# A change to a kernel

A Trainium2 kernel in Tile for eight cores. Each change is traced through the code before it is run; then its result is given, and at the end why.

## The inputs

From the reference program:

~~~python
kernel_name = 'mk_flamingo_gated_d2_seqx_r4_683667'
~~~

The reference program's inputs, by name, type and shape, before any split over the cores:

~~~text
x: bfloat16 [8, 256, 256]
ctx_1024: bfloat16 [8, 256, 256]
g_xattn: bfloat16 [2]
g_ffn: bfloat16 [2]
L0_ffn_gate_w: bfloat16 [32, 256]
L0_ffn_gate_bias: bfloat16 [32]
L0_ffn_w_gate: bfloat16 [32, 128, 256]
L0_ffn_w_up: bfloat16 [32, 128, 256]
L0_ffn_w_down: bfloat16 [32, 256, 128]
L0_ffn_sh_gate: bfloat16 [256, 256]
L0_ffn_sh_up: bfloat16 [256, 256]
L0_ffn_sh_down: bfloat16 [256, 256]
L1_xattn_Wq: bfloat16 [256, 256]
L1_xattn_bq: bfloat16 [256]
L1_xattn_Wk: bfloat16 [256, 256]
L1_xattn_bk: bfloat16 [256]
L1_xattn_Wv: bfloat16 [256, 256]
L1_xattn_bv: bfloat16 [256]
L1_xattn_Wo: bfloat16 [256, 256]
L1_xattn_bo: bfloat16 [256]
L1_ffn_gate_w: bfloat16 [2, 256]
L1_ffn_w1: bfloat16 [2, 256, 1024]
L1_ffn_b1: bfloat16 [2, 1024]
L1_ffn_w2: bfloat16 [2, 1024, 256]
L1_ffn_b2: bfloat16 [2, 256]
L1_ffn_sw1: bfloat16 [256, 1024]
L1_ffn_sb1: bfloat16 [1024]
L1_ffn_sw2: bfloat16 [1024, 256]
L1_ffn_sb2: bfloat16 [256]
~~~

## The kernel

This version passes the check below.

~~~python
import numpy as np
import ml_dtypes
from concourse import mybir, bass
BF = mybir.dt.bfloat16
F32 = mybir.dt.float32
ACTF = mybir.ActivationFunctionType
ALU = mybir.AluOpType
AX = mybir.AxisListType
NEG = -1.0e30
I32 = mybir.dt.int32
RSQ_MAGIC = float(0x5F3759DF - (1 << 22))
GROUPS = [list(range(8))]
def input_shard_spec():
    r = ("core_a", "core_b", "hbm")
    return {
        "x": (r, None, None),
        "ctx_1024": (r, None, None),
        "L0_ffn_w_gate": (r, None, None),
        "L0_ffn_w_up": (r, None, None),
        "L0_ffn_w_down": (r, None, None),
    }
def _constants():
    i = np.arange(128)
    ident = np.eye(128)
    d = i[None, :] - i[:, None]
    t0 = np.where(d >= 0, 0.9 ** np.clip(d, 0, None), 0.0)
    t1 = 0.9 ** (d + 128.0)
    b = lambda a: a.astype(np.float32).astype(ml_dtypes.bfloat16)
    t0h, t1h = b(t0), b(t1)
    t0l, t1l = b(t0 - t0h.astype(np.float64)), b(t1 - t1h.astype(np.float64))
    k = np.arange(192)
    m0 = np.where(np.abs(i[:, None] - k[None]) <= 64, 0.0, NEG)
    m1 = np.where(np.abs(64 + i[:, None] - k[None]) <= 64, 0.0, NEG)
    mt = np.where(np.abs(d) <= 64, 0.0, NEG)
    j = np.arange(64)
    mb = np.concatenate([np.where(j[:, None] <= j[None], 0.0, NEG), np.where(j[None] <= j[:, None], 0.0, NEG)], 0)
    parts = [t0h, t0l, t1h, t1l, ident, m0, m1, mt, mb]
    out = np.concatenate([b(np.asarray(p, dtype=np.float32)) for p in parts], 1)
    offs, o = [], 0
    for p in parts:
        offs.append((o, o + p.shape[1]))
        o += p.shape[1]
    return out, offs
def kernel(tc, ins, outs):
    ET = mybir.EngineType
    with tc.manual_schedule(engines={ET.PE, ET.Activation, ET.DVE, ET.SP}):
        _body(tc, ins, outs)
def _body(tc, ins, outs):
    nc = tc.nc
    V, S, P, T, D = nc.vector, nc.scalar, nc.gpsimd, nc.tensor, nc.sync
    out = outs[0]
    cst_np, offs = _constants()
    cst_d = nc.inline_tensor(cst_np, name="cst")
    with (
        tc.sbuf_pool(name="keep", bufs=1) as kp,
        tc.sbuf_pool(name="work", bufs=2) as wp,
        tc.sbuf_pool(name="moe", bufs=6) as mp,
        tc.psum_pool(name="psg", bufs=3) as pg,
        tc.psum_pool(name="psa", bufs=4) as pa,
        tc.psum_pool(name="pso", bufs=1) as po,
    ):
        def gbank(dt=F32, name="g"):
            return pg.tile([128, 512 if dt == F32 else 1024], dt, name=name, tag="g")
        def abank(dt=F32, name="a"):
            return pa.tile([128, 512 if dt == F32 else 1024], dt, name=name, tag="a")
        def obank(dt=F32, name="o"):
            return po.tile([128, 512 if dt == F32 else 1024], dt, name=name, tag="o")
        def K(shape, dt, name):
            return kp.tile(shape, dt, name=name)
        def cp(eng, o, i):
            if eng is S:
                S.copy(o, i)
            else:
                eng.tensor_copy(o, i)
        def mm(o, l, r, start, stop):
            T.matmul(o, l, r, start=start, stop=stop, skip_group_check=True)
        x_sb = K([128, 2, 256], BF, "x_sb")
        c_sb = K([128, 2, 256], BF, "c_sb")
        cst = K([128, cst_np.shape[1]], BF, "cst_sb")
        gw = K([32, 256], BF, "gw")
        nT = offs[4][1]
        D.dma_start(out=x_sb[:], in_=ins["x"][0].rearrange("(a p) f -> p a f", p=128))
        D.dma_start(out=c_sb[:], in_=ins["ctx_1024"][0].rearrange("(a p) f -> p a f", p=128))
        D.dma_start(out=cst[:, 0:nT], in_=cst_d[:, 0:nT])
        C = [cst[:, a:b] for a, b in offs]
        t0h, t0l, t1h, t1l, ident, mS0, mS1, mT, mB = C
        gts = K([128, 4], F32, "gts")
        graw = K([128, 4], BF, "graw")
        P.dma_start(out=graw[:, 0:2], in_=ins["g_xattn"][:].partition_broadcast(128))
        P.dma_start(out=graw[:, 2:4], in_=ins["g_ffn"][:].partition_broadcast(128))
        gbias = K([128, 32], BF, "gbias")
        P.dma_start(out=gbias[:], in_=ins["L0_ffn_gate_bias"][:].partition_broadcast(128))
        D.dma_start(out=gw[:], in_=ins["L0_ffn_gate_w"][:, :])
        weg = K([128, 4, 256], BF, "weg")
        weu = K([128, 4, 256], BF, "weu")
        wed = K([128, 4, 256], BF, "wed")
        D.dma_start(out=weg[:], in_=ins["L0_ffn_w_gate"].rearrange("e i h -> i e h"))
        D.dma_start(out=weu[:], in_=ins["L0_ffn_w_up"].rearrange("e i h -> i e h"))
        D.dma_start(out=wed[:], in_=ins["L0_ffn_w_down"].rearrange("e (p a) i -> p e (a i)", a=2))
        shg = K([128, 2, 256], BF, "shg")
        shu = K([128, 2, 256], BF, "shu")
        shd = K([128, 2, 256], BF, "shd")
        wk = K([128, 2, 256], BF, "wk")
        wv = K([128, 2, 256], BF, "wv")
        wq = K([128, 2, 256], BF, "wq")
        wo = K([128, 2, 256], BF, "wo")
        for t_, n_ in ((shg, "L0_ffn_sh_gate"), (shu, "L0_ffn_sh_up"), (shd, "L0_ffn_sh_down"),
                       (wk, "L1_xattn_Wk"), (wv, "L1_xattn_Wv"), (wq, "L1_xattn_Wq"), (wo, "L1_xattn_Wo")):
            D.dma_start(out=t_[:], in_=ins[n_].rearrange("(a p) f -> p a f", p=128))
        brow = K([8, 4, 32], BF, "brow")
        P.memset(brow[:].rearrange("r j d -> r (j d)"), 0.0)
        D.dma_start(out=brow[0:4, :, 0:16], in_=ins["L1_xattn_bq"].rearrange("(s j d) -> s j d", s=4, j=4))
        D.dma_start(out=brow[4:8, :, 0:16], in_=ins["L1_xattn_bk"].rearrange("(s j d) -> s j d", s=4, j=4))
        bvo = K([1, 2, 256], BF, "bvo")
        D.dma_start(out=bvo[0:1, 0, :], in_=ins["L1_xattn_bv"][:].unsqueeze(0))
        D.dma_start(out=bvo[0:1, 1, :], in_=ins["L1_xattn_bo"][:].unsqueeze(0))
        D.dma_start(out=cst[:, nT:], in_=cst_d[:, nT:])
        gw1b = K([128, 2, 256], BF, "gw1b")
        D.dma_start(out=gw1b[:].rearrange("p a f -> p (a f)"), in_=ins["L1_ffn_gate_w"].rearrange("a f -> (a f)").partition_broadcast(128))
        ones = K([128, 512], BF, "ones")
        V.memset(ones[:], 1.0)
        identf = K([128, 128], F32, "identf")
        wkT = K([128, 2, 4, 4, 32], BF, "wkT")
        wqT = K([128, 2, 4, 4, 32], BF, "wqT")
        vv = K([128, 2, 16, 17], BF, "vv")
        mpad = K([128, 2, 4, 128], BF, "mpad")
        P.tensor_copy(identf[:], ident)
        P.memset(wkT[:].rearrange("p c s j d -> p (c s j d)"), 0.0)
        P.memset(wqT[:].rearrange("p c s j d -> p (c s j d)"), 0.0)
        P.memset(vv[:].rearrange("p a h d -> p (a h d)"), 1.0)
        P.memset(mpad[:].rearrange("p a s c -> p (a s c)"), 0.0)
        w1 = K([128, 3, 2, 1024], BF, "w1")
        w2 = K([128, 24, 256], BF, "w2")
        b1r = K([24, 128], BF, "b1r")
        b2r = K([3, 256], BF, "b2r")
        def load_ffn(gate, first):
            if first:
                D.dma_start(out=b1r[0:16, :], in_=ins["L1_ffn_b1"].rearrange("e (k p) -> (e k) p", p=128))
                D.dma_start(out=b1r[16:24, :], in_=ins["L1_ffn_sb1"].rearrange("(k p) -> k p", p=128))
                D.dma_start(out=b2r[0:2, :], in_=ins["L1_ffn_b2"][:, :])
                D.dma_start(out=b2r[2:3, :], in_=ins["L1_ffn_sb2"][:].unsqueeze(0))
            for e in ((2,) if first else (0, 1)):
                P.tensor_copy(w1[0:1, e, 0, 0:1], gate)
                P.tensor_copy(w2[0:1, 8 * e, 0:1], gate)
                w1d = ins["L1_ffn_sw1"] if e == 2 else ins["L1_ffn_w1"][e]
                w2d = ins["L1_ffn_sw2"] if e == 2 else ins["L1_ffn_w2"][e]
                D.dma_start(out=w1[:, e], in_=w1d.rearrange("(c p) h -> p c h", p=128))
                D.dma_start(out=w2[:, 8 * e:8 * e + 8], in_=w2d.rearrange("(k p) f -> p k f", p=128))
        def rsqrt(rs, var, name):
            vh = wp.tile([128, 1], F32, name="vh_" + name)
            na = wp.tile([128, 1], F32, name="na_" + name)
            V.tensor_scalar(vh[:], var, 1e-5, 0.5, ALU.add, ALU.mult)
            yield
            V.tensor_scalar(rs.bitcast(I32), vh[:].bitcast(I32), -0.5, RSQ_MAGIC, ALU.mult, ALU.add)
            yield
            for _ in range(2):
                V.scalar_tensor_tensor(na[:], rs, vh[:], rs, ALU.mult, ALU.mult)
                yield
                V.scalar_tensor_tensor(rs, na[:], 1.5, rs, ALU.subtract, ALU.mult)
                yield
        def rsqrt_act(rs, var):
            S.activation(rs, var, ACTF.Ln, bias=eps[:])
            S.activation(rs, rs, ACTF.Exp, scale=-0.5)
        def run(g, n=1000):
            for _ in range(n):
                if next(g, "end") == "end":
                    return False
            return True
        def robin(*gs):
            gs = list(gs)
            while gs:
                gs = [g for g in gs if run(g, 1)]
        eps = K([128, 1], F32, "eps")
        V.memset(eps[:], 1e-5)
        wps = obank(name="warm")
        for _ in range(5):
            mm(wps[:], ones[:, 0:128], ones[:], True, True)
        csq = K([128, 2, 256], F32, "csq")
        chi = K([128, 2, 256], BF, "chi")
        clo = K([128, 2, 256], BF, "clo")
        for a in range(2):
            S.activation(csq[:, a, :], c_sb[:, a, :], ACTF.Square)
        S.activation(gts[:], graw[:], ACTF.Tanh)
        tgx0, tgx1, tgf0, tgf1 = (gts[:, k:k + 1] for k in range(4))
        x1 = K([128, 2, 256], F32, "x1")
        hln = K([128, 2, 256], F32, "hln")
        hhi = K([128, 2, 2, 128], BF, "hhi")
        hlo = K([128, 2, 2, 128], BF, "hlo")
        mva = K([128, 2, 2], F32, "mv_a")
        rsa = K([128, 2], F32, "rs_a")
        Rps = [abank(name="Rps"), abank(name="Rps")]
        def xstats(tt):
            st = wp.tile([128, 6], F32, name="st_a")
            V.bn_stats(st[:], x_sb[:, tt, :])
            yield
            V.bn_aggr(mva[:, tt, :], st[:])
            yield
            rs = rsa[:, tt:tt + 1]
            yield from rsqrt(rs, mva[:, tt, 1:2], "a")
            V.tensor_tensor(rs, rs, tgx0, ALU.mult)
            yield
        def csplit():
            for a in range(2):
                yield
                V.tensor_tensor(chi[:, a, :], c_sb[:, a, :], c_sb[:, a, :], ALU.mult)
            for a in range(2):
                yield
                V.tensor_tensor(clo[:, a, :], csq[:, a, :], chi[:, a, :], ALU.subtract)
        robin(xstats(0), xstats(1), csplit())
        for n, (m, c_) in enumerate(((t0h, chi), (t0l, chi), (t0h, clo))):
            mm(Rps[0][:, 0:256], m, c_[:, 0, :], n == 0, n == 2)
        for n, (m, c_, a) in enumerate(((t1h, chi, 0), (t1l, chi, 0), (t0h, chi, 1), (t0l, chi, 1), (t1h, clo, 0), (t0h, clo, 1))):
            mm(Rps[1][:, 0:256], m, c_[:, a, :], n == 0, n == 5)
        def ln0(tt):
            if tt:
                yield
                yield
            tmp = wp.tile([128, 256], F32, name="tmpA")
            V.scalar_tensor_tensor(tmp[:], x_sb[:, tt, :], mva[:, tt, 0:1], Rps[tt][:, 0:256], ALU.subtract, ALU.mult)
            yield
            V.scalar_tensor_tensor(x1[:, tt, :], tmp[:], rsa[:, tt:tt + 1], x_sb[:, tt, :], ALU.mult, ALU.add)
            yield
            st = wp.tile([128, 6], F32, name="st_b")
            mv = wp.tile([128, 2], F32, name="mv_b")
            rs = wp.tile([128, 1], F32, name="rs_b")
            V.bn_stats(st[:], x1[:, tt, :])
            yield
            V.bn_aggr(mv[:], st[:])
            yield
            yield from rsqrt(rs[:], mv[:, 1:2], "b")
            V.tensor_scalar(hln[:, tt, :], x1[:, tt, :], mv[:, 0:1], rs[:], ALU.subtract, ALU.mult)
        robin(ln0(0), ln0(1))
        gwT = K([128, 2, 32], BF, "gwT")
        ps = obank(BF, name="gwtp")
        for c in range(2):
            T.transpose(ps[:, c * 32:(c + 1) * 32], gw[:, c * 128:(c + 1) * 128], ident[:32, :32])
        S.copy(gwT[:].rearrange("p c e -> p (c e)"), ps[:, 0:64])
        shgT = K([128, 2, 256], BF, "shgT")
        shuT = K([128, 2, 256], BF, "shuT")
        shdT = K([128, 2, 256], BF, "shdT")
        wvT = K([128, 2, 256], BF, "wvT")
        woT = K([128, 2, 256], BF, "woT")
        wegT = K([128, 4, 2, 128], BF, "wegT")
        weuT = K([128, 4, 2, 128], BF, "weuT")
        wedT = K([128, 4, 256], BF, "wedT")
        def e_t(src, dst, e2, eng, bk):
            ps = bk(BF, name="wtp")
            for ee in range(2):
                for c in range(2):
                    T.transpose(ps[:, (ee * 2 + c) * 128:(ee * 2 + c + 1) * 128], src[:, e2 * 2 + ee, c * 128:(c + 1) * 128], ident)
            cp(eng, dst[:, e2 * 2:e2 * 2 + 2].rearrange("p e c i -> p (e c i)"), ps[:, 0:512])
        def d_t(e2, eng, bk):
            ps = bk(BF, name="wtp")
            for ee in range(2):
                for a in range(2):
                    T.transpose(ps[:, (ee * 2 + a) * 128:(ee * 2 + a + 1) * 128], wed[:, e2 * 2 + ee, a * 128:(a + 1) * 128], ident)
            for ee in range(2):
                cp(eng, wedT[:, e2 * 2 + ee, :].rearrange("i (p a) -> i a p", a=2), ps[:, ee * 256:(ee + 1) * 256].rearrange("i (a p) -> i a p", a=2))
        def sq_t(src, dst, eng, bk):
            ps = bk(BF, name="wtp")
            for c in range(2):
                for o in range(2):
                    T.transpose(ps[:, c * 256 + o * 128:c * 256 + (o + 1) * 128], src[:, o, c * 128:(c + 1) * 128], ident)
            cp(eng, dst[:].rearrange("p c o -> p (c o)"), ps[:, 0:512])
        def sq_tp(src, dst, scale, bk):
            ps = bk(BF, name="wtp")
            for c in range(2):
                for o in range(2):
                    T.transpose(ps[:, c * 256 + o * 128:c * 256 + (o + 1) * 128], src[:, o, c * 128:(c + 1) * 128], ident)
            for c in range(2):
                S.activation(dst[:, c, :, :, 0:16], ps[:, c * 256:(c + 1) * 256].rearrange("p (s j d) -> p s j d", s=4, j=4), ACTF.Copy, scale=scale)
        e_t(weg, wegT, 0, S, gbank)
        e_t(weg, wegT, 1, S, gbank)
        e_t(weu, weuT, 0, S, gbank)
        e_t(weu, weuT, 1, S, gbank)
        def h_t(tt):
            tps = abank(name="tps")
            for c in range(2):
                T.transpose(tps[:, c * 128:(c + 1) * 128], hln[:, tt, c * 128:(c + 1) * 128], identf[:])
            S.copy(hhi[:, tt].rearrange("p c t -> p (c t)"), tps[:, 0:256])
            V.tensor_tensor(hlo[:, tt].rearrange("p c t -> p (c t)"), tps[:, 0:256], hhi[:, tt].rearrange("p c t -> p (c t)"), ALU.subtract)
        d_t(0, S, gbank)
        d_t(1, S, gbank)
        sq_t(shg, shgT, S, gbank)
        h_t(0)
        sq_t(shu, shuT, S, gbank)
        sq_t(shd, shdT, S, gbank)
        h_t(1)
        every = K([128, 2, 8, 2, 128], BF, "every")
        with tc.collective(replica_groups=GROUPS, shared_outs=[every[:]], sems=2) as cc:
            incs = [cc.remote_dma_broadcast_einops(
                every[:, tt].rearrange("p r c t -> p r (c t)"), hhi[:, tt].rearrange("p c t -> p (c t)"),
                remote_sem=cc.sems[tt], repeat="R p f -> S p R f") for tt in range(2)]
            for tt in range(2):
                cc.wait_inc(cc.sems[tt], incs[tt], acquire=[every[:, tt]])
        lg = obank(name="lg")
        n = 0
        for tt in range(2):
            for c in range(2):
                for hh in (hhi, hlo):
                    mm(lg[:, tt * 32:(tt + 1) * 32], hh[:, tt, c, :], gwT[:, c, :], n == 0, n == 7)
                    n += 1
        ex = wp.tile([128, 2, 32], F32, name="ex")
        S.activation(ex[:].rearrange("p a e -> p (a e)"), lg[:, 0:64], ACTF.Exp, scale=-1.0)
        S.preload_act_table_set("silu_and_others")
        load_ffn(every[0:1, 1, 7, 1, 0:1], True)
        comb = K([128, 2, 32], F32, "comb")
        def router():
            sc0 = wp.tile([128, 2, 32], F32, name="sc0")
            V.tensor_scalar(ex[:], ex[:], 1.0, None, ALU.add)
            yield
            V.reciprocal(sc0[:], ex[:])
            yield
            sc = wp.tile([128, 2, 32], F32, name="sc")
            V.tensor_tensor(sc[:], sc0[:], gbias[:].unsqueeze(1).to_broadcast([128, 2, 32]), ALU.add)
            yield
            s4 = sc[:].rearrange("p a (g k) -> p (a g) k", k=4)
            mx = wp.tile([128, 16, 2], F32, name="mx")
            mn = wp.tile([128, 16, 2], F32, name="mn")
            V.tensor_tensor(mx[:], s4[:, :, 0:2], s4[:, :, 2:4], ALU.max)
            V.tensor_tensor(mn[:], s4[:, :, 0:2], s4[:, :, 2:4], ALU.min)
            yield
            t1_ = wp.tile([128, 16], F32, name="t1_")
            t2_ = wp.tile([128, 16], F32, name="t2_")
            t3_ = wp.tile([128, 16], F32, name="t3_")
            V.tensor_tensor(t1_[:], mx[:, :, 0], mx[:, :, 1], ALU.max)
            V.tensor_tensor(t2_[:], mx[:, :, 0], mx[:, :, 1], ALU.min)
            V.tensor_tensor(t3_[:], mn[:, :, 0], mn[:, :, 1], ALU.max)
            yield
            V.tensor_tensor(t2_[:], t2_[:], t3_[:], ALU.max)
            yield
            gsx = wp.tile([128, 2, 12], F32, name="gsx")
            V.memset(gsx[:, :, 8:12], 1.0e30)
            V.tensor_tensor(gsx[:, :, 0:8], t1_[:].rearrange("p (a g) -> p a g", a=2), t2_[:].rearrange("p (a g) -> p a g", a=2), ALU.add)
            yield
            def pick(tt):
                v8 = wp.tile([128, 8], F32, name="v8")
                rep = wp.tile([128, 12], F32, name="rep")
                V.max(v8[:], gsx[:, tt, :])
                yield
                V.match_replace(rep[:], v8[:], gsx[:, tt, :], NEG)
                yield
                msk = wp.tile([128, 8, 4], F32, name="msk")
                V.scalar_tensor_tensor(msk[:], rep[:, 0:8].unsqueeze(2).to_broadcast([128, 8, 4]), NEG, sc[:, tt, :].rearrange("p (g k) -> p g k", k=4), ALU.is_equal, ALU.mult)
                yield
                mskf = msk[:].rearrange("p g k -> p (g k)")
                w8 = wp.tile([128, 8], F32, name="w8")
                rep2 = wp.tile([128, 32], F32, name="rep2")
                V.max(w8[:], mskf)
                yield
                V.match_replace(rep2[:], w8[:], mskf, NEG)
                yield
                ssum = wp.tile([128, 1], F32, name="ssum")
                selw = wp.tile([128, 32], F32, name="selw")
                V.scalar_tensor_tensor(selw[:], rep2[:], NEG, sc0[:, tt, :], ALU.is_equal, ALU.mult, accum_out=ssum[:])
                yield
                V.tensor_scalar(ssum[:], ssum[:], 1e-20, None, ALU.add)
                yield
                V.reciprocal(ssum[:], ssum[:])
                yield
                V.tensor_scalar(comb[:, tt, :], selw[:], ssum[:], 2.5, ALU.mult, ALU.mult)
            p0, p1 = pick(0), pick(1)
            more = True
            while more:
                more = run(p0, 1)
                more = run(p1, 1) or more
                yield
        cps = obank(name="cps")
        combT = K([32, 2, 128], BF, "combT")
        call = nc.dram_tensor("call", [2, 4, 8, 128], BF)
        cb = K([128, 2, 4, 8, 128], BF, "cb")
        def comb_exchange():
            for tt in range(2):
                T.transpose(cps[0:32, tt * 128:(tt + 1) * 128], comb[:, tt, :], identf[:])
            S.copy(combT[:].rearrange("e a t -> e (a t)"), cps[0:32, 0:256])
            with tc.collective(replica_groups=GROUPS, shared_outs=[call[:, :, :, :]], sems=1) as cc:
                inc = 0
                for tt in range(2):
                    inc += cc.remote_dma_broadcast_einops(
                        call[tt], combT[:, tt, :], remote_sem=cc.sems[0], rearrange="R (S e) t -> S e R t")
                cc.wait_inc(cc.sems[0], inc, acquire=[call[:, :, :, :]])
            for tt in range(2):
                for e in range(0, 4, 2):
                    D.dma_start(out=cb[:, tt, e:e + 2].rearrange("p e r t -> p (e r t)"),
                                in_=call[tt, e:e + 2].rearrange("e r t -> (e r t)").partition_broadcast(128))
            load_ffn(cb[0:1, 1, 3, 0, 0:1], False)
        ssg = mp.tile([128, 512], BF, name="ssg")
        sact = K([128, 2, 256], BF, "sact")
        cT = K([128, 2, 256], BF, "cT")
        bqk = K([128, 8], F32, "bqk")
        nrow = K([128, 1], F32, "nrow")
        kT = K([128, 4, 256], BF, "kT")
        x1s = K([128, 2, 256], F32, "x1s")
        def prep():
            gps, ups = abank(name="sgp"), abank(name="sup")
            for w_, ps in ((shgT, gps), (shuT, ups)):
                for m in range(2):
                    for c in range(2):
                        mm(ps[:, m * 256:(m + 1) * 256], w_[:, c, m * 128:(m + 1) * 128], hhi[:, :, c, :], m == 0 and c == 0, m == 1 and c == 1)
            S.activation(ssg[:], gps[:], ACTF.Silu)
            yield
            V.tensor_tensor(sact[:].rearrange("p m t -> p (m t)"), ssg[:], ups[:], ALU.mult)
            sq_tp(wk, wkT, 1.0, abank)
            yield
            sq_t(c_sb, cT, S, abank)
            ps = abank(BF, name="btp")
            T.transpose(ps[:, 0:8], brow[:].rearrange("r j d -> r (j d)"), ident[:8, :8])
            V.tensor_reduce(nrow[:], ident.rearrange("p (j d) -> p j d", d=32)[:, :, 16:17], AX.XY, ALU.add, negate=True)
            V.tensor_copy(bqk[:], ps[:, 0:8])
            yield
            sq_t(wv, wvT, S, abank)
            V.tensor_scalar(bqk[:, 0:4], bqk[:, 0:4], 0.25, None, ALU.mult)
            V.tensor_scalar(bqk[:, 4:8], bqk[:, 4:8], nrow[:], None, ALU.add)
            yield
            for s2 in range(2):
                ps = abank(name="kps")
                for s_ in range(2):
                    for c in range(2):
                        mm(ps[:, s_ * 256:(s_ + 1) * 256], wkT[:, c, s2 * 2 + s_].rearrange("p j d -> p (j d)"), cT[:, c, :], s_ == 0 and c == 0, s_ == 1 and c == 1)
                for s_ in range(2):
                    S.activation(kT[:, s2 * 2 + s_, :], ps[:, s_ * 256:(s_ + 1) * 256], ACTF.Identity, bias=bqk[:, 4 + 2 * s2 + s_:5 + 2 * s2 + s_])
                yield
            ps = abank(name="vps")
            for s_ in range(2):
                mm(ps[:, s_ * 256:(s_ + 1) * 256], ones[0:1, 0:128], bvo[0:1, 0, :], s_ == 0, False)
                for c in range(2):
                    mm(ps[:, s_ * 256:(s_ + 1) * 256], cT[:, c, s_ * 128:(s_ + 1) * 128], wvT[:, c, :], False, s_ == 1 and c == 1)
            S.copy(vv[:, :, :, 0:16], ps[:].rearrange("p (a h d) -> p a h d", a=2, d=16))
            yield
            sq_tp(wq, wqT, 0.25, abank)
            yield
            sq_t(wo, woT, S, abank)
            yield
            sps = abank(name="sps")
            for tt in range(2):
                for m in range(2):
                    mm(sps[:, tt * 256:(tt + 1) * 256], sact[:, m, tt * 128:(tt + 1) * 128], shdT[:, m, :], tt == 0 and m == 0, tt == 1 and m == 1)
            V.scalar_tensor_tensor(x1s[:].rearrange("p a f -> p (a f)"), sps[:], tgf0, x1[:].rearrange("p a f -> p (a f)"), ALU.mult, ALU.add)
            yield
        send = K([128, 2, 8, 256], BF, "send")
        part = K([128, 2, 8, 256], BF, "part")
        a1s = {}
        obs = {}
        def gu(tt, u):
            q, e = u // 4, u % 4
            GU = gbank(name="GU")
            hr = every[:, tt, 2 * q:2 * q + 2]
            for half, w_ in ((0, wegT), (1, weuT)):
                for c in range(2):
                    mm(GU[:, half * 256:half * 256 + 256], w_[:, e, c, :], hr[:, :, c, :], half == 0 and c == 0, half == 1 and c == 1)
            sg = mp.tile([128, 256], BF, name="sg")
            a1 = mp.tile([128, 256], BF, name="a1", bufs=26)
            S.activation(sg[:], GU[:, 0:256], ACTF.Silu)
            V.tensor_tensor(a1[:], sg[:], GU[:, 256:512], ALU.mult)
            a1s[tt, u] = a1
        a2s = {}
        def scale(tt, u):
            q, e = u // 4, u % 4
            a2 = mp.tile([128, 256], BF, name="a2")
            V.tensor_tensor(a2[:], a1s[tt, u][:], cb[:, tt, e, 2 * q:2 * q + 2, :].rearrange("p r t -> p (r t)"), ALU.mult)
            a2s[tt, u] = a2
        def down(tt, u, ev):
            q, e = u // 4, u % 4
            if e == 0:
                obs[tt, q] = obank()
            ob, a2 = obs[tt, q], a2s[tt, u]
            for r in range(2):
                mm(ob[:, r * 256:(r + 1) * 256], a2[:, r * 128:(r + 1) * 128], wedT[:, e, :], e == 0 and r == 0, e == 3 and r == 1)
            if e == 3:
                cp(ev(q), send[:, tt, 2 * q:2 * q + 2, :].rearrange("p r f -> p (r f)"), ob[:])
        def exchange(tt):
            with tc.collective(replica_groups=GROUPS, shared_outs=[part[:, tt]], sems=1) as cc:
                inc = cc.remote_dma_broadcast_einops(part[:, tt], send[:, tt], remote_sem=cc.sems[0], rearrange="R p S f -> S p R f")
                cc.wait_inc(cc.sems[0], inc, acquire=[part[:, tt]])
        osend = K([128, 2, 256], BF, "osend")
        oall = K([128, 2, 8, 256], BF, "oall")
        x2s, q2s, x3s, yTs = {}, {}, {}, {}
        lock = [None]
        def layer1(tt, engs):
            ps = gbank(name="red")
            for r in range(8):
                mm(ps[:, 0:256], ident, part[:, tt, r, :], r == 0, r == 7)
            yield 1.3
            x2 = wp.tile([128, 256], F32, name="x2")
            V.scalar_tensor_tensor(x2[:], ps[:, 0:256], tgf0, x1s[:, tt, :], ALU.mult, ALU.add)
            st = wp.tile([128, 6], F32, name="st_c")
            mv = wp.tile([128, 2], F32, name="mv_c")
            rs = wp.tile([128, 1], F32, name="rs_c")
            V.bn_stats(st[:], x2[:])
            V.bn_aggr(mv[:], st[:])
            mS = mS1 if tt else mS0
            k0 = 64 * tt
            sbk = {}
            def smask(r, j):
                sbk[r, j] = abank(name="S")
                mm(sbk[r, j][:, 0:384].rearrange("p (s k) -> p s k", s=2), ident, mS.unsqueeze(1).to_broadcast([128, 2, 192]), True, False)
            def claim():
                if lock[0] is None:
                    lock[0] = tt
                    for j in range(4):
                        smask(0, j)
                return lock[0] == tt
            claim()
            yield 1.0
            rsqrt_act(rs[:], mv[:, 1:2])
            yield 0.7
            xn = wp.tile([128, 256], BF, name="xn")
            V.tensor_scalar(xn[:], x2[:], mv[:, 0:1], rs[:], ALU.subtract, ALU.mult)
            yield 0.45
            ps = gbank(BF, name="xtp")
            for c in range(2):
                T.transpose(ps[:, c * 128:(c + 1) * 128], xn[:, c * 128:(c + 1) * 128], ident)
            xnT = wp.tile([128, 2, 128], BF, name="xnT")
            S.copy(xnT[:].rearrange("p c t -> p (c t)"), ps[:, 0:256])
            yield 0.8
            qps = gbank(name="qps")
            for s_ in range(4):
                for c in range(2):
                    mm(qps[:, s_ * 128:(s_ + 1) * 128], wqT[:, c, s_].rearrange("p j d -> p (j d)"), xnT[:, c, :], s_ == 0 and c == 0, s_ == 3 and c == 1)
            yield 0.7
            q1 = wp.tile([128, 4, 128], BF, name="q1")
            bq_b = bqk[:, 0:4].unsqueeze(2).to_broadcast([128, 4, 128])
            V.tensor_tensor(q1[:], qps[:].rearrange("p (s t) -> p s t", s=4), bq_b, ALU.add)
            yield 0.75
            def smm(r, j, s_):
                mm(sbk[r, j][:, s_ * 192:(s_ + 1) * 192], q1[32 * j:32 * j + 32, r * 2 + s_, :], kT[32 * j:32 * j + 32, r * 2 + s_, k0:k0 + 192], False, s_ == 1)
            while lock[0] != tt and not claim():
                yield None
            for s_ in range(2):
                for j in range(4):
                    smm(0, j, s_)
            yield 0.5
            for r in range(2):
                for j in range(4):
                    V.tensor_reduce(mpad[:, tt, r * 2:r * 2 + 2, 32 * j + 16], sbk[r, j][:, 0:384].rearrange("p (s k) -> p s k", s=2), AX.X, ALU.max)
                    yield 0.47
                    if r == 0:
                        smask(1, j)
                        for s_ in range(2):
                            smm(1, j, s_)
            mps = gbank(name="mps")
            for s_ in range(4):
                mm(mps[:, s_ * 128:(s_ + 1) * 128], mpad[:, tt, s_, :], ident, s_ == 0, s_ == 3)
            sak = []
            for j in range(4):
                sak.append(abank(name="SA"))
                mm(sak[j][:].rearrange("p (s k) -> p s k", s=4), ident, mT.unsqueeze(1).to_broadcast([128, 4, 128]), True, False)
            yield 0.5
            q2 = wp.tile([128, 4, 128], BF, name="q2")
            V.tensor_tensor(q2[:], q1[:], mps[:].rearrange("p (s t) -> p s t", s=4), ALU.add)
            yield 0.8
            pA = wp.tile([128, 4, 4, 128], BF, name="pA")
            pB = wp.tile([128, 4, 4, 64], BF, name="pB")
            for s_ in range(4):
                for j in range(4):
                    mm(sak[j][:, s_ * 128:(s_ + 1) * 128], kT[32 * j:32 * j + 32, s_, 128 * tt:128 * tt + 128], q2[32 * j:32 * j + 32, s_, :], False, s_ == 3)
            yield 0.5
            kb0, q0, pb = (128, 64, 0) if tt == 0 else (64, 0, 64)
            sbb = []
            for j in range(4):
                S.activation(pA[:, j].rearrange("p s q -> p (s q)"), sak[j][:], ACTF.Exp)
                yield 0.48
                sbb.append(abank(name="SB"))
                mm(sbb[j][pb:pb + 64, 0:256].rearrange("p (s k) -> p s k", s=4), ident[pb:pb + 64, pb:pb + 64], mB[pb:pb + 64, :].unsqueeze(1).to_broadcast([64, 4, 64]), True, False)
                for s_ in range(4):
                    mm(sbb[j][pb:pb + 64, s_ * 64:(s_ + 1) * 64], kT[32 * j:32 * j + 32, s_, kb0:kb0 + 64], q2[32 * j:32 * j + 32, s_, q0:q0 + 64], False, s_ == 3)
            lock[0] = None
            pv = gbank(name="pv")
            pv3 = pv[:, 0:272].rearrange("p (h d) -> p h d", d=17)
            for n in range(16):
                h = (n % 4) * 4 + n // 4
                mm(pv3[:, h, :], pA[:, h % 4, h // 4, :], vv[:, tt, h, :], n == 0, False)
            for j in range(4):
                S.activation(pB[pb:pb + 64, j].rearrange("p s q -> p (s q)"), sbb[j][pb:pb + 64, 0:256], ACTF.Exp)
                yield 0.26
            for n in range(16):
                h = (n % 4) * 4 + n // 4
                mm(pv3[q0:q0 + 64, h, :], pB[pb:pb + 64, h % 4, h // 4, :], vv[pb:pb + 64, 1 - tt, h, :], False, n == 15)
            yield 0.7
            rec = wp.tile([128, 16, 1], F32, name="rec")
            V.reciprocal(rec[:], pv3[:, :, 16:17])
            cx = wp.tile([128, 16, 16], BF, name="cx")
            V.tensor_tensor(cx[:], pv3[:, :, 0:16], rec[:].to_broadcast([128, 16, 16]), ALU.mult)
            yield 0.8
            ps = gbank(BF, name="cxtp")
            for c in range(2):
                T.transpose(ps[:, c * 128:(c + 1) * 128], cx[:].rearrange("p h d -> p (h d)")[:, c * 128:(c + 1) * 128], ident)
            cxT = wp.tile([128, 2, 128], BF, name="cxT")
            S.copy(cxT[:].rearrange("p c t -> p (c t)"), ps[:, 0:256])
            yield 0.8
            ps = gbank(name="aps")
            mm(ps[:, 0:256], ones[0:1, 0:128], bvo[0:1, 1, :], True, False)
            for c in range(2):
                mm(ps[:, 0:256], cxT[:, c, :], woT[:, c, :], False, c == 1)
            yield 0.6
            x3 = wp.tile([128, 256], F32, name="x3")
            x3s[tt] = x3
            V.scalar_tensor_tensor(x3[:], ps[:, 0:256], tgx1, x2[:], ALU.mult, ALU.add)
            st = wp.tile([128, 6], F32, name="st_d")
            mv = wp.tile([128, 2], F32, name="mv_d")
            rs = wp.tile([128, 1], F32, name="rs_d")
            V.bn_stats(st[:], x3[:])
            V.bn_aggr(mv[:], st[:])
            yield 1.0
            rsqrt_act(rs[:], mv[:, 1:2])
            junk = wp.tile([128, 256], F32, name="junk")
            sd = wp.tile([128, 1], F32, name="sd")
            V.scalar_tensor_tensor(junk[:], x3[:], mv[:, 0:1], gwd[:], ALU.subtract, ALU.mult, accum_out=sd[:])
            yield 0.7
            r0 = wp.tile([128, 1], F32, name="r0")
            y = wp.tile([128, 2, 256], BF, name="y")
            V.tensor_scalar(y[:, 1, :], x3[:], mv[:, 0:1], rs[:], ALU.subtract, ALU.mult)
            V.tensor_scalar(r0[:], sd[:], 0.0, rs[:], ALU.is_ge, ALU.mult)
            V.tensor_scalar(y[:, 0, :], x3[:], mv[:, 0:1], r0[:], ALU.subtract, ALU.mult)
            yield 0.5
            yT = wp.tile([128, 3, 2, 128], BF, name="yT")
            yTs[tt] = yT
            for w_, dst in ((1, 2), (0, 0)):
                ps = gbank(BF, name="ytp")
                for c in range(2):
                    T.transpose(ps[:, c * 128:(c + 1) * 128], y[:, w_, c * 128:(c + 1) * 128], ident)
                cp(S if w_ else V, yT[:, dst].rearrange("p c t -> p (c t)"), ps[:, 0:256])
            V.tensor_tensor(yT[:, 1], yT[:, 2], yT[:, 0], ALU.subtract)
            yield 0.8
            yield from ffn(tt, engs)
        def ffn(tt, engs):
            yT = yTs[tt]
            fo = obank(name="fo")
            mm(fo[:, 0:256], ones[0:3, 0:128], b2r[:], True, False)
            order = (4, 5, 0, 1, 2, 3)
            hds = []
            def f2(i):
                for k in range(4):
                    mm(fo[:, 0:256], hds[i][:, k, :], w2[:, order[i] * 4 + k, :], False, i == 5 and k == 3)
            for i, g in enumerate(order):
                ps = gbank(name="hid")
                hd = wp.tile([128, 4, 128], BF, name="hd", tag="hd", bufs=6)
                hds.append(hd)
                for k in range(4):
                    kk = g * 4 + k
                    e, col = kk // 8, (kk % 8) * 128
                    for c in range(2):
                        mm(ps[:, k * 128:(k + 1) * 128], w1[:, e, c, col:col + 128], yT[:, e, c, :], k == 0 and c == 0, k == 3 and c == 1)
                for k in range(4):
                    kk = g * 4 + k
                    if engs[k] == "S":
                        S.activation(hd[:, k, :], ps[:, k * 128:(k + 1) * 128], ACTF.Relu, bias=b1c[:, kk:kk + 1])
                    else:
                        V.tensor_scalar(hd[:, k, :], ps[:, k * 128:(k + 1) * 128], b1c[:, kk:kk + 1], 0.0, ALU.add, ALU.max)
                if i >= 2:
                    f2(i - 2)
                yield 0.9
            f2(4)
            f2(5)
            V.scalar_tensor_tensor(osend[:, tt, :], fo[:, 0:256], tgf1, x3s[tt][:], ALU.mult, ALU.add)
            with tc.collective(replica_groups=GROUPS, shared_outs=[oall[:, tt]], sems=1) as cc:
                inc = cc.remote_dma_broadcast_einops(oall[:, tt], osend[:, tt, :], remote_sem=cc.sems[0], repeat="R p f -> S p R f")
                cc.wait_inc(cc.sems[0], inc, acquire=[oall[:, tt]])
            D.dma_start(out=out[:, tt * 128:(tt + 1) * 128, :].rearrange("r p f -> p r f"), in_=oall[:, tt])
            yield 0.1
        gwd = K([128, 256], F32, "gwd")
        P.tensor_tensor(gwd[:], gw1b[:, 0, :], gw1b[:, 1, :], ALU.subtract)
        b1c = K([128, 24], F32, "b1c")
        R, lp = router(), prep()
        run(lp, 1)
        exchanged = False
        for u in range(22):
            gu(u // 16, u % 16)
            if not run(R, 2) and not exchanged:
                exchanged = True
                comb_exchange()
            run(lp, 1)
        run(lp)
        scale(0, 0)
        scale(0, 1)
        for u in range(16):
            if u + 2 < 16:
                scale(0, u + 2)
            down(0, u, lambda q: V if q % 2 else S)
            if u % 4 == 3:
                gu(1, 6 + u // 2 - 1)
                gu(1, 6 + u // 2)
        exchange(0)
        gu(1, 14)
        gu(1, 15)
        S.preload_act_table_set("natural_log_exp_and_others")
        ps = abank(BF, name="b1tp")
        T.transpose(ps[:, 0:24], b1r[:], ident[:24, :24])
        V.tensor_copy(b1c[:], ps[:, 0:24])
        scale(1, 0)
        scale(1, 1)
        for u in range(16):
            if u + 2 < 16:
                scale(1, u + 2)
            down(1, u, lambda q: V if q % 2 else S)
        exchange(1)
        streams = [[0.0, layer1(0, "SSVS")], [4.0, layer1(1, "SVSV")]]
        while streams:
            st_ = min(streams, key=lambda z: z[0])
            d = next(st_[1], "end")
            if d == "end":
                streams.remove(st_)
            elif d is None:
                st_[0] = min(z[0] for z in streams if z is not st_) + 0.01
            else:
                st_[0] += d
~~~

## The check

Each version is built for the chip and then run in the instruction-level simulator with its race detector on. The run must end, and the outputs must be finite and agree with the reference within bounds. A version can fail by a data race, a semaphore race, a deadlock, NaN or inf, wrong values, a read of memory that it has not written, or a refusal by the build. The simulator fills memory that was never written with NaN and refuses most reads of bytes that still belong to an earlier tile. Tile gives a tile its slot at its first write; tiles of one tag take their slots in the order in which the code first writes them, while other ready work may be reordered; a deadlock over slots is found when the kernel is built.

## Change 1, to the kernel above

~~~diff
--- before.py
+++ after.py
@@ -462,7 +462,7 @@
         def down(tt, u, ev):
             q, e = u // 4, u % 4
             if e == 0:
-                obs[tt, q] = obank()
+                obs[tt, q] = gbank() if tt else abank()
             ob, a2 = obs[tt, q], a2s[tt, u]
             for r in range(2):
                 mm(ob[:, r * 256:(r + 1) * 256], a2[:, r * 128:(r + 1) * 128], wedT[:, e, :], e == 0 and r == 0, e == 3 and r == 1)
@@ -476,6 +476,10 @@
         oall = K([128, 2, 8, 256], BF, "oall")
         x2s, q2s, x3s, yTs = {}, {}, {}, {}
         lock = [None]
+        tail = obank(name="tail")
+        def fill(n=1):
+            for _ in range(n):
+                mm(tail[:, 256:512], ident, ones[:, 0:256], False, False)
         def layer1(tt, engs):
             ps = gbank(name="red")
             for r in range(8):
@@ -491,6 +495,7 @@
             mS = mS1 if tt else mS0
             k0 = 64 * tt
             sbk = {}
+            sak = []
             def smask(r, j):
                 sbk[r, j] = abank(name="S")
                 mm(sbk[r, j][:, 0:384].rearrange("p (s k) -> p s k", s=2), ident, mS.unsqueeze(1).to_broadcast([128, 2, 192]), True, False)
@@ -536,15 +541,17 @@
                     yield 0.47
                     if r == 0:
                         smask(1, j)
-                        for s_ in range(2):
-                            smm(1, j, s_)
+                        if j % 2:
+                            for s_ in range(2):
+                                smm(1, j - 1, s_)
+                                smm(1, j, s_)
+                    else:
+                        sak.append(abank(name="SA"))
+                        mm(sak[j][:].rearrange("p (s k) -> p s k", s=4), ident, mT.unsqueeze(1).to_broadcast([128, 4, 128]), True, False)
+                        fill()
             mps = gbank(name="mps")
             for s_ in range(4):
                 mm(mps[:, s_ * 128:(s_ + 1) * 128], mpad[:, tt, s_, :], ident, s_ == 0, s_ == 3)
-            sak = []
-            for j in range(4):
-                sak.append(abank(name="SA"))
-                mm(sak[j][:].rearrange("p (s k) -> p s k", s=4), ident, mT.unsqueeze(1).to_broadcast([128, 4, 128]), True, False)
             yield 0.5
             q2 = wp.tile([128, 4, 128], BF, name="q2")
             V.tensor_tensor(q2[:], q1[:], mps[:].rearrange("p (s t) -> p s t", s=4), ALU.add)
@@ -625,7 +632,7 @@
             yield from ffn(tt, engs)
         def ffn(tt, engs):
             yT = yTs[tt]
-            fo = obank(name="fo")
+            fo = tail
             mm(fo[:, 0:256], ones[0:3, 0:128], b2r[:], True, False)
             order = (4, 5, 0, 1, 2, 3)
             hds = []
@@ -681,20 +688,25 @@
                 gu(1, 6 + u // 2 - 1)
                 gu(1, 6 + u // 2)
         exchange(0)
-        gu(1, 14)
-        gu(1, 15)
-        S.preload_act_table_set("natural_log_exp_and_others")
-        ps = abank(BF, name="b1tp")
-        T.transpose(ps[:, 0:24], b1r[:], ident[:24, :24])
-        V.tensor_copy(b1c[:], ps[:, 0:24])
-        scale(1, 0)
-        scale(1, 1)
-        for u in range(16):
-            if u + 2 < 16:
-                scale(1, u + 2)
-            down(1, u, lambda q: V if q % 2 else S)
-        exchange(1)
-        streams = [[0.0, layer1(0, "SSVS")], [4.0, layer1(1, "SVSV")]]
+        def rest():
+            gu(1, 14)
+            yield 0.5
+            gu(1, 15)
+            yield 0.5
+            S.preload_act_table_set("natural_log_exp_and_others")
+            ps = abank(BF, name="b1tp")
+            T.transpose(ps[:, 0:24], b1r[:], ident[:24, :24])
+            V.tensor_copy(b1c[:], ps[:, 0:24])
+            scale(1, 0)
+            scale(1, 1)
+            for u in range(16):
+                if u + 2 < 16:
+                    scale(1, u + 2)
+                down(1, u, lambda q: V if q % 2 else S)
+                yield 0.3
+            exchange(1)
+            yield 0.1
+        streams = [[0.0, rest()], [4.0, layer1(0, "SSVS")], [10.0, layer1(1, "SVSV")]]
         while streams:
             st_ = min(streams, key=lambda z: z[0])
             d = next(st_[1], "end")
@@ -704,3 +716,5 @@
                 st_[0] = min(z[0] for z in streams if z is not st_) + 0.01
             else:
                 st_[0] += d
+                if st_[0] > 7:
+                    fill()
~~~

### Trace

**Step 1. The hunks.**
1. `down`: `obs[tt, q]` moves from tag "o" (1 bank) to "g" (3 banks) for tt=1 and to "a" (4 banks) for tt=0.
2. New tile `tail`, tag "o"; `fill()` adds `ident` × `ones` into `tail[:, 256:512]` with start False.
3. `sak = []` moves up.
4. Reduce loop: the r=1 score matmuls are issued in pairs of j; the SA masks move into the r=1 trips, each followed by `fill()`.
5. `fo = tail` for both halves, columns 0:256.
6. The second-half work becomes the generator `rest()`; streams start at 0.0, 4.0 and 10.0.
7. `fill()` runs after a stream step that ends above 7.

**Step 2. The schedule by hand.** `rest` runs gu(1,14) at 0.0, gu(1,15) at 0.5, then trip u at 1.0+0.3u. Trip 0 is at 1.0, trip 10 near 4.0, trip 15 at 5.5, and `exchange(1)` at 5.8. layer1(0) writes `red` at 4.0, reads it and claims at 5.3, then goes 6.3, 7.0, 7.45, 8.25, 8.95 and 9.7 (the first scores). Eight reduces run from 10.2 to 13.96, counting resumptions. q2 comes at 14.46, the SA matmuls at 15.26, the Exps from 15.76, the lock release at 17.68, the `rec` segment at 19.42, the `ffn` start at 24.62 and its end at 30.02. layer1(1) starts at 10.0, reaches the lock wait at 15.7, and claims at about 17.69.

**Step 3. Do the two FFNs share `tail[:, 0:256]` at once?** This would be fatal: `mm(fo[:, 0:256], ones[0:3, 0:128], b2r[:], True, False)` of half 1 would clear half 0's partial sum. From its claim, half 1 spends 0.5+3.76+0.5+0.8+0.5+1.92+1.04+0.7+0.8+0.8+0.6+1.0+0.7+0.5+0.8 = 14.92 before `ffn`, so it starts at about 32.61. Half 0 issues its last `f2` and `V.scalar_tensor_tensor(osend[:, tt, :], fo[:, 0:256], ...)` at 30.02. Code order is therefore read, then restart, and Tile's tracking of that tile orders the write after the read. The margin is 2.6 units, so no interleaving occurs.

**Step 4. Does `fill` read stale PSUM?** Its first call comes at about 7, long before `fo` is written. It has start False, so it adds where the bit is set. Tag "o" has one bank. `wps` set bits over all 512 columns. Then `lg`'s first matmul (n == 0, start True, 128 output partitions) cleared the whole bank; the Trainium skill's PSUM page states that the clear covers the 2 KiB bank on every quadrant written. `lg` then set columns 0:64 only, and `cps` touches columns 0:256 of quadrant 0. Columns 256:512 thus have clear bits on all quadrants, and the first `fill` overwrites. The passing `GU` depends on the same bank-wide clear for its second half. Later fills add ones to finite values, and nobody reads those columns.

**Step 5. Do fills disturb `fo`?** A matmul without start clears no bits, and the columns are disjoint, so the sums in 0:256 stay. The start matmul of `ffn` clears the bits of 256:512, and the next fill overwrites there. Both operands are bf16 with 128 partitions: `ident` [128,128] and `ones[:, 0:256]`, both written early. N=256 fp32 fits the half bank.

**Step 6. Bank conflict between a fill and VectorE's read of `fo`?** At 30.02 VectorE reads columns 0:256, and the loop then issues a fill into the same bank. Disjoint columns would still collide on silicon, by the same PSUM page. However, both go through the one tile `tail`, and Tile serializes two engines on one bank within a tensor. The fill waits for VectorE, which waits only for `f2(5)`, earlier on TensorE; no cycle.

**Step 7. Slot "o".** After `cps`, whose last reader is the `combT` copy, only `tail` uses the tag: `down` left it, and `fo` is `tail`. `tail`'s first write comes after that copy in code. One slot is enough.

**Step 8. Slots "g".** The second-half obs tiles are each held for four trips. q=2 spans 3.4 to 4.3, with `red` written at 4.0 in the middle. q=3 starts at 4.6 while `red` is still open until 5.3, and is evacuated at 5.5. With the order q2, red, q3 at most three are open, and q2 is evacuated by trip 11 before q3 is written. Even a strict rotation gives q3 the slot of q0, already copied out.

Later, half 1's `pv` is written at 25.67 and read at 27.41; half 0's `hid` tiles fall at 24.62, 25.52, 26.42 and 27.32. A rotation gives a, b, then c for `pv`, then a, b again. The next `hid`, at about 28.22, follows the `pv` reads. Half 0's `pv` (17.68 to 19.42) meets no "g" tile of half 1, whose `mps` is at 21.95.

**Step 9. Slots "a".** First-half obs tiles come after `run(lp)` has emptied `prep`; the gu calls between them use "g". `b1tp` is copied out at 1.0. The claim at 5.3 takes four slots whose readers are already issued. Half 1's claim at 17.69 needs SB slots whose pB Exps are issued at 17.68, 17.94, 18.20 and 18.46. Those Exps depend only on TensorE work before the claim and have no half-1 ScalarE work ahead of them, so ScalarE reaches them.

**Step 10. The reduce loop.** r=0, j=0: reduce, yield, `smask(1,0)`, no scores. j=1: `smask(1,1)`, then smm(1,0,0), smm(1,1,0), smm(1,0,1), smm(1,1,1). j=2: mask only; j=3: mask and scores for 2 and 3. All r=1 scores precede the first r=1 reduce. Each mask with start precedes its scores, and j=0 and j=1 have separate banks, so row tiles do not share one.

At r=1 each SA mask takes the slot of an S tile whose reduce was just issued; `sak[j]` is appended in order j=0..3. `mps` still follows all eight reduces. The list has four entries before the kT×q2 matmuls.

**Step 11. `rest` and its data.** `b1c` is written at 1.0, well before 24.62. The table preload follows the last Silu (gu(1,15)); only copies come from `rest` after it. `part[:, 1]` is acquired by the collective issued at 5.8, and layer1(1) first reads it at 10.0.

Across cores: TensorE waits at `red` for `exchange(0)`, whose sends were all issued before any second-half `down`, so no core waits for itself through another. `exchange(0)`, `exchange(1)` and the output collectives keep their order. VectorE's q=3 copy at 5.5 follows the `x2` read, which needs only `red` matmuls issued earlier.

**Step 12. Weighing.** No fault was found. The riskiest new access is the first `fill`, a start-False matmul onto a bank that earlier tiles used; `lg`'s `n == 0` start closes it. Second is `fo = tail` shared by both halves, closed by the lock spacing. The forecast is a pass, with remaining doubt about how the builder treats a tile first written without start.

Verdict before the run: it passes the check (chance of passing: 80 in 100).

### Result

The version passed the check.

## Why change 1 passed

A near version deadlocked:

~~~text
concourse.bass_interp.DeadlockException: Deadlock detected!
Tile S_1001 (needed by I-1002, InstMatmult from kernel.py::76) is waiting for a slot of tag 'a' of pool 'psa' (bufs=4); all of that tag's slots are held by S_995, S_997, S_999, a_979.
If the tiles on a line above must be live at the same time, raise bufs= for their tag or give some of them another tag.
Core 0, ins I-1003, InstMatmult from kernel.py::76 deadlocked waiting for instruction I-1002, InstMatmult from kernel.py::76 to start in instruction I-1003
Core 0, ins I-1004, InstMatmult from kernel.py::76 deadlocked waiting for instruction I-1003, InstMatmult from kernel.py::76 to start in instruction I-1004
[cut]
~~~

From that version to this one:

~~~diff
--- before.py
+++ after.py
@@ -463,5 +463,5 @@
             q, e = u // 4, u % 4
             if e == 0:
-                obs[tt, q] = abank()
+                obs[tt, q] = gbank() if tt else abank()
             ob, a2 = obs[tt, q], a2s[tt, u]
             for r in range(2):
~~~

The easiest place to break is the second-half accumulator in `down`, which stays open for four trips while `layer1(0)` runs between them. By the yields, trips 12 to 15 fall at 4.6, 4.9, 5.2 and 5.5, and `claim()` at 5.3 writes four `abank(name="S")` tiles, the whole of `psa` (bufs=4). Trip 15, with the last matmuls and the copy that empties the accumulator, is issued after the claim.

In the near version that accumulator was `abank()`. The message shows the result: `S_1001`, needed by I-1002, waits, with `S_995`, `S_997`, `S_999` and `a_979` holding the slots. `a_979` is the q=3 tile: only `down` calls `abank()` with its default name, and the copy that empties every earlier such tile is issued before the claim. I-1003 and I-1004 are shown waiting behind I-1002; by the yields, the next two matmuls that the code issues after the claim are trip 15's, so the last work on `a_979` stands behind the tile that waits for its slot, and `a_979` could not be released.

`gbank() if tt else abank()` puts the second-half tiles in tag "g" (3 slots). Around 5.3 only `red` and the q=3 tile are open there, and nothing else in "g" is written before 5.5. The claim then finds four "a" slots whose readers are already issued.

The rule comes from the message and the code: a tile needing a slot must not precede, on an engine whose order `tc.manual_schedule` fixes, the work that frees it.

On a chip. No chip run of this version is shown, and a pass in the simulator leaves that open.

The trace in hindsight. The forecast was right. Steps 8 and 9 decided it: the second-half accumulators count against "g", and "The claim at 5.3 takes four slots whose readers are already issued".

Step 8 is false in "a strict rotation gives q3 the slot of q0". In the order q0, q1, q2, `red`, q3 with three slots, q3 follows q1; `red` follows q0. q1 was copied out at 3.1, so the conclusion stands.

Step 12 ranked `fill` and `fo = tail` as the riskiest, while the near run broke on the accumulator's tag. The result settles the doubt about a tile first written without start, for the simulator. No step rested on left-out lines.

To carry over. When a multi-step PSUM accumulation is interleaved with a stream that takes all slots of one tag in a single segment, check whether the accumulator is still open at that point in that tag, and whether its last matmul is issued later on the same engine.
